# A change to a kernel

A Trainium2 kernel in raw Bass. Each change is traced through the code before it is run; then its result is given, and at the end why.

## The inputs

From the reference program:

~~~python
kernel_name = 'mk_gnn_preln_d2_gnn_r8_e4f5ab'
~~~

The reference program's inputs, by name, type and shape:

~~~text
x: float32 [6250, 96]
src: int32 [106250]
dst: int32 [106250]
L0_gnn_qW: float32 [96, 96]
L0_gnn_kW: float32 [96, 96]
L0_gnn_vW: float32 [96, 96]
L1_gnn_W_gcn: float32 [96, 96]
L1_gnn_b_gcn: float32 [96]
L1_gnn_W_lin: float32 [96, 96]
L1_gnn_b_lin: float32 [96]
~~~

## The kernel

This version passes the check below. Parts that the changes do not touch are left out, as marked.

~~~python
from contextlib import ExitStack
import concourse.bass as bass
from concourse import mybir
ALU = mybir.AluOpType
ACT = mybir.ActivationFunctionType
AX = mybir.AxisListType
F32 = mybir.dt.float32
BF16 = mybir.dt.bfloat16
I32 = mybir.dt.int32
U8 = mybir.dt.uint8
P = 128
HEADS = 4
EPS = 1e-5
CLIP = 10.0
GRP = 4
# ... lines 16 to 22 stand in the diff
    def __call__(self, ins):
        ins.then_inc(self.sem, 1)
        self.n += 1
    def wait(self, but=0):
        if self.n > but:
            self.eng.wait_ge(self.sem, self.n - but)
    def link(self, ins):
        self(ins)
        self.wait()
def gnn_kernel(nc, x, src, dst, qW, kW, vW, W_gcn, b_gcn, W_lin, b_lin, out):
    N, D = x.shape
    E = src.shape[0]
    DH = D // HEADS
    MSG = D + HEADS
    NB = -(-N // P)
    NS = NB + 1
    FULL = N // P
    REST = N - FULL * P
    NCOL = -(-E // (P * TPI)) * TPI
    LAST = E - (P - 1) * NCOL
    PAD_KEY = NB * P
    NT = -(-((E + NB * (P - 1)) // P) // TPI) * TPI
    NTP = NT + TPI
    GROUPS = NT // P + 1
    TAIL = NT - (GROUPS - 1) * P
    HT = NTP // 2
    ITERS = NT // TPI
    LANE = 1024
    HALF = LANE // 2
# ... lines 52 to 61 stand in the diff
    assert NS == 5 * PER and PER == 2 * UNIT
    BACK = P * NCOL // LANE
    ctx = ExitStack()
    with ctx:
        def sb(name, shape, dt=F32):
            return ctx.enter_context(nc.sbuf_tensor(name, shape, dt))
        def ps(name):
            return ctx.enter_context(nc.psum_tensor(name, [P, 512], F32))
        def sem(name):
# ... lines 71 to 76 stand in the diff
        Q = sb("Q", [P, NS, D])
        T1 = sb("T1", [P, NS, D])
        sums = sb("sums", [P, NS, MSG])
        G = sb("G", [P, NS, D])
        gf = G[:, :, :].rearrange("p b d -> p (b d)")
        back_pair = gf[:, 0:2 * LANE].bitcast(I32).rearrange("p (c k) -> p c k", k=2)
        nxt_i = gf[:, 2 * LANE:2 * LANE + NCOL].bitcast(I32)
        sign_out = gf[:, 2 * LANE + NCOL:2 * LANE + 2 * NCOL].bitcast(BF16).rearrange("p (k c) -> p k c", k=2)
        src_i = sb("src_i", [P, NCOL], I32)
        dst_i = sb("dst_i", [P, NCOL], I32)
        bkt_b = sb("bkt_b", [P, NT], BF16)
        low_b = sb("low_b", [P, NT], BF16)
        pair1 = sb("pair1", [P, NCOL, 2], I32)
# ... lines 90 to 98 stand in the diff
        over = sb("over", [P, 2, NB])
        rows = sb("rows", [P, GROUPS, 2 * P], I32)
        rows_f = sb("rows_f", [P, 2 * P])
# ... lines 102 to 113 stand in the diff
        iota_n = sb("iota_n", [P, P])
        iota_b = sb("iota_b", [P, P], BF16)
        diff = sb("diff", [P, P])
        ident = sb("ident", [P, P])
        ident_b = sb("ident_b", [P, P], BF16)
        ones = sb("ones", [P, P])
        zero_b = sb("zero_b", [P, P], BF16)
# ... lines 121 to 137 stand in the diff
        var = sb("var", [P, NS])
        rstd = sb("rstd", [P, NS])
# ... lines 140 to 159 left out
        psA = [ps("psA0"), ps("psA1")]
        psB = [ps("psB0"), ps("psB1")]
        turned_hot = [psA[n][:, 0:GRP * P // 2].bitcast(BF16) for n in range(2)]
# ... lines 163 to 168 stand in the diff
        s_pads = sem("pads_set")
# ... lines 170 to 175 stand in the diff
        s_begun = sem("begun_made")
        s_tile = sem("tile_data_on_pe")
        s_tiled = sem("tile_data_kept")
        s_vf = sem("vector_chain_unsorted")
        s_stat = sem("inverse_roots0")
# ... lines 181 to 189 left out
        s_lane = [[sem(f"lane_done{k}{h}") for h in range(2)] for k in range(2)]
        s_plain = [[sem(f"signs_off{k}{h}") for h in range(2)] for k in range(2)]
        s_turn = [[sem(f"sort_turned{k}{h}") for h in range(2)] for k in range(2)]
# ... lines 193 to 200 stand in the diff
        s_root = [sem("root0"), sem("root1")]
# ... lines 202 to 213 left out
        s_rows = sem("rows_loaded")
# ... lines 215 to 217 left out
        s_edge0 = sem("edges0_unpacked")
# ... lines 219 to 231 left out
        s_msg = sem("messages_made")
# ... lines 233 to 241 left out
        def wide(t, b0, b1):
            return t[:, b0:b1].rearrange("p (b a) -> p b a", a=1).to_broadcast([P, b1 - b0, D])
        block = ctx.enter_context(nc.Block())
        @block.sync
        def _(sp):
# ... lines 247 to 256 left out
            def store_table(k, table):
                blocks = table.rearrange("(b p) w -> p b w", p=P)
                with sp.Fori(0, NS // PER) as i:
                    for u in range(2):
                        sp.wait_ge(s_pkv[k], i * PER + (u + 1) * UNIT)
                        at = i * PER + u * UNIT
                        sp.dma_start(blocks[:, bass.ds(at, UNIT), :],
# ... lines 264 to 269 stand in the diff
                full = min(b1, FULL)
                sp.dma_start(out[b0 * P:full * P, :].rearrange("(b p) d -> p b d", p=P), T1[:, b0:full, :]).then_inc(s_out, 16)
            sp.dma_start(out[FULL * P:N, :], T1[0:REST, FULL, :]).then_inc(s_out, 16)
            sp.wait_ge(s_out, 16 * (len(CHUNKS) + 1))
        @block.gpsimd
        def _(pool):
            nc.gpsimd.iota(iota_t, [[1, NTP]], base=0, channel_multiplier=0,
                           allow_small_or_imprecise_dtypes=True).then_inc(s_iota, 1)
            nc.gpsimd.iota(iota_n[:], [[1, P]], base=0, channel_multiplier=0,
                           allow_small_or_imprecise_dtypes=True).then_inc(s_iota, 1)
            nc.gpsimd.iota(diff[:], [[1, P]], base=0, channel_multiplier=-1,
# ... lines 281 to 296 stand in the diff
                        pool.wait_ge(s_idx[k], i * GPI + (g + 1))
                        if not first:
                            pool.wait_ge(free, i * GPI + (g + 1 - GPI))
                        pool.sem_inc(s_pool, 1)
                        for j in range(GRP):
                            n = g * GRP + j
                            nc.gpsimd.indirect_dma_start(
                                out=got[:, n, 0:width], out_offset=None, in_=table,
                                in_offset=bass.IndirectOffsetOnAxis(ap=idx_ring[:, n:n + 1], axis=0)).then_inc(s_got[k][g], 16)
                one(0, True)
                if after_first:
                    after_first()
                with pool.Fori(1, ITERS) as i:
                    one(i, False)
            def stage_tiles(k):
                def one(i, first):
                    for u in range(2):
# ... lines 314 to 316 left out
                        if not first:
                            pool.wait_ge(s_pT[k], i * PER + ((u + 1) * UNIT - PER))
                            pool.sem_inc(s_pool, 1)
                        nc.gpsimd.tensor_copy(stage[:, u, :, :].rearrange("p b d -> p (b d)"),
                                              H[:, bass.ds(i * PER + u * UNIT, UNIT), :].rearrange("p b d -> p (b d)")
                                              ).then_inc(s_pstage[k], 1)
# ... lines 323 to 328 stand in the diff
            nc.gpsimd.tensor_scalar(H[:, :, :], H[:, :, :], 0.0, None, ALU.max).then_inc(s_act[0], 1)
# ... lines 330 to 338 stand in the diff
            gathers(1, g_table, D, s_part[1])
            for n, (b0, b1) in enumerate(CHUNKS):
                pool.wait_ge(s_mish, n + 1)
                nc.gpsimd.tensor_tensor(T1[:, b0:b1, :], T1[:, b0:b1, :], X[:, b0:b1, :], ALU.add).then_inc(s_fin, 1)
        @block.scalar
        def _(act):
# ... lines 345 to 352 left out
            def root_of(k, n):
                cut = bass.ds(n * PER, PER) if k else slice(0, NS)
                act.wait_ge(s_var[k], n + 1)
                nc.scalar.activation(rstd[:, cut], var[:, cut], ACT.Sqrt).then_inc(s_root[k], 1)
# ... lines 357 to 363 stand in the diff
                    for h in range(2):
                        cut = slice(h * HALF, (h + 1) * HALF)
                        act.wait_ge(s_lane[k][h], s + 1)
                        nc.scalar.activation(plain[:, cut], keys[0][:, cut], ACT.Copy,
                                             scale=signs[:, s:s + 1]).then_inc(s_plain[k][h], 1)
                    for h in range(2):
                        cut = slice(h * HALF, (h + 1) * HALF)
                        act.wait_ge(s_back[k][h], s + 1)
# ... lines 372 to 378 stand in the diff
                        act.wait_ge(s_pmm[k], b - 1)
                    nc.scalar.copy(hT[:, j % 2, :], psA[j % 2][0:D, 0:P]).then_inc(s_phT[k], 1)
                def products(b, j, i, first):
                    bank = psB[j % 2]
                    act.wait_ge(s_pmm[k], b + 1)
                    nc.scalar.copy(Q[:, bass.ds(b, 1), :].rearrange("p a d -> p (a d)"),
                                   bank[:, D:2 * D] if k else bank[:, 0:D]).then_inc(s_pq[k], 1)
                    if k == 0:
                        if j % UNIT == 0 and not first:
                            act.wait_ge(s_tab[k][j // UNIT], i * 16)
                        nc.scalar.copy(kv_stage[:, j, :], bank[:, D:3 * D]).then_inc(s_pkv[k], 1)
                    else:
                        nc.scalar.activation(G[:, bass.ds(b, 1), :].rearrange("p a d -> p (a d)"), bank[:, 0:D], ACT.Copy,
                                             scale=dinv[:, bass.ds(b, 1)]).then_inc(s_pkv[k], 1)
                def chunk(i, first=False, last=False):
                    keep_turned(i * PER, 0, first)
                    for j in range(PER):
                        if j + 1 < PER:
                            keep_turned(i * PER + (j + 1), j + 1, first)
# ... lines 398 to 415 stand in the diff
                sort_turns(0, lambda s: None)
                act.wait_ge(s_pair, 2)
                act.dma_start(list1[0:BACK * LANE, :].rearrange("(p c) k -> p (c k)", p=BACK),
                              back_pair[0:BACK, :, :].rearrange("p c k -> p (c k)")).then_inc(s_list1, 16)
            with act.Else():
# ... lines 421 to 435 stand in the diff
                for g in range(GPI):
# ... lines 437 to 462 left out
            with act.Fori(1, ITERS) as i:
                attention(i, False)
            act.wait_ge(s_degr, 1)
            nc.scalar.activation(root[:], deg[:], ACT.Sqrt).then_inc(s_degroot, 1)
# ... lines 467 to 473 stand in the diff
            with act.Fori(0, ITERS) as i:
# ... lines 475 to 477 left out
            for n, (b0, b1) in enumerate(CHUNKS):
                act.wait_ge(s_y, n + 1)
                nc.scalar.activation(H[:, b0:b1, :], G[:, b0:b1, :], ACT.Exp).then_inc(s_ye, 1)
# ... lines 481 to 490 stand in the diff
                        for n in range(TURNS):
                            c = h * HALF + n * P
                            mm = nc.tensor.transpose(psA[h][:, n:P * TURNS:TURNS], plain[:, c:c + P], ident[:])
                        mm.then_inc(s_turn[k][h], 1)
                    for h in range(2):
                        pe.wait_ge(s_cross[k][h], s + 1)
                        for n in range(TURNS):
# ... lines 498 to 513 stand in the diff
                    if not (first and j < 2):
                        pe.wait_ge(s_phT[k], b - 1)
                    nc.tensor.transpose(psA[j % 2][0:D, 0:P], stage[:, j // UNIT, j % UNIT, :], ident[:]).then_inc(s_pT[k], 1)
                def chunk(i, first):
                    turn(i * PER, 0, i, first)
                    for j in range(PER):
                        b = i * PER + j
                        if j + 1 < PER:
                            turn(b + 1, j + 1, i, first)
                        pe.wait_ge(s_phT[k], b + 1)
                        if not (first and j < 2):
# ... lines 525 to 554 stand in the diff
                    mm = nc.tensor.transpose(turned_hot[g % 2][:, j * P:(j + 1) * P], hot_b[:, g, j, :], ident_b[:])
                mm.then_inc(s_hotp, 1)
# ... lines 557 to 567 left out
            def attention(i, first):
                buckets = load_buckets(i * TPI + (LEAD + GRP), TPI)
                for g in range(GPI):
# ... lines 571 to 589 left out
                    mm.then_inc(s_part[0], 1)
            pe.wait_ge(s_tiled, 1)
# ... lines 592 to 594 left out
            queries(0, load_buckets(LEAD, GRP), 0)
# ... lines 596 to 602 stand in the diff
                if g >= 2:
                    pe.wait_ge(s_rowk, g - 1)
                nc.tensor.transpose(psA[g % 2][:, 0:T], rows_f[0:T, 0:2 * P:2], ident[0:T, 0:T])
                nc.tensor.transpose(psA[g % 2][:, P:P + T], rows_f[0:T, 1:2 * P:2],
                                    ident[0:T, 0:T]).then_inc(s_rowT, 1)
# ... lines 608 to 623 left out
        def _(dve):
# ... lines 625 to 627 left out
            nc.vector.memset(X[:, FULL:NS, :], 0.0)
            nc.vector.memset(ones[:], 1.0)
# ... lines 630 to 659 stand in the diff
                    if after:
# ... lines 661 to 682 left out
                for lev in range(1, IN_LANE):
                    start = max(ready)
                    ready = [start, start]
                    for e in reversed(range(lev)):
# ... lines 687 to 692 stand in the diff
                ready = [c.n, c.n]
                for s in range(ACROSS + 1):
# ... lines 695 to 720 left out
                    for e, h in steps:
                        src_b = (start_at + (IN_LANE - 2 - e)) % 2
                        cut = slice(h * HALF, (h + 1) * HALF)
                        assert e > 0 or src_b == 1
# ... lines 725 to 756 stand in the diff
                v.link(nc.vector.tensor_scalar(mean[:, cut], mean[:, cut], 1.0 / D, None, ALU.mult))
                return nc.vector.tensor_tensor(H[:, cut, :], X[:, cut, :], wide(mean, b0, b1), ALU.subtract)
            def variance(k, b0, b1):
                cut = slice(b0, b1)
                v.link(nc.vector.tensor_reduce(var[:, cut], T1[:, cut, :], AX.X, ALU.add))
                nc.vector.tensor_scalar(var[:, cut], var[:, cut], 1.0 / D, EPS, ALU.mult, ALU.add).then_inc(s_var[k], 1)
            def inverse_root(k, b0, b1, n=0):
                dve.wait_ge(s_root[k], n + 1)
                return nc.vector.reciprocal(rstd[:, b0:b1], rstd[:, b0:b1])
            dve.wait_ge(s_edges, 16 * 6)
# ... lines 767 to 837 stand in the diff
                    T = P if g < GROUPS - 1 else TAIL
                    if g < GROUPS:
                        if g >= 1:
                            dve.wait_ge(s_rowT, g)
                        nc.vector.tensor_copy(rows_f[0:T, :], rows[0:T, g, :]).then_inc(s_rowf, 1)
                    if g >= 1:
                        T = P if g - 1 < GROUPS - 1 else TAIL
# ... lines 845 to 1023 left out
~~~

## The check

Each version is built for the chip and then run in the instruction-level simulator with its race detector on. The run must end, and the outputs must be finite and agree with the reference within bounds. A version can fail by a data race, a semaphore race, a deadlock, NaN or inf, wrong values, a read of memory that it has not written, or a refusal by the build. The simulator fills memory that was never written with NaN and refuses most reads of bytes that still belong to an earlier tile.

## Change 1, to the kernel above

~~~diff
--- before.py
+++ after.py
@@ -16,7 +16,9 @@
 GPI = 4
 LEAD = 2 * GRP
 TPI = GRP * GPI
-PARTNER_BITS, LOW_BITS, BUCKET_AT, NORMAL_BIT = 13, 7, 21, 27
+NODE_BITS, NORMAL_BIT = 13, 27
+LOW_BITS = 7
+ANY_NODE = (1 << NODE_BITS) - 1
 class Chain:
     def __init__(self, eng, sem):
         self.eng, self.sem, self.n = eng, sem, 0
@@ -52,10 +54,12 @@
     IN_LANE = LANE.bit_length() - 1
     ACROSS = P.bit_length() - 1
     TURNS = HALF // P
-    NEVER = (1 << NORMAL_BIT) | (NB << BUCKET_AT) | (1 << (PARTNER_BITS + LOW_BITS))
-    assert 0 < LAST <= NCOL and HT <= 512 and 0 < TAIL < P and NCOL <= NT
-    assert NCOL + NB <= LANE and NT <= LANE and NS * P <= 1 << PARTNER_BITS and NS < 64
-    assert GROUPS * P <= NTP and P * NCOL % LANE == 0
+    NEVER = (1 << NORMAL_BIT) | (ANY_NODE << NODE_BITS)
+    SIDE = 64
+    FIRST_ROWS = 4
+    assert 0 < LAST <= NCOL and HT + 2 * GROUPS <= 512 and 0 < TAIL < P and NCOL <= NT
+    assert NCOL <= LANE and NS * P <= ANY_NODE and NS < SIDE and -(-E // P) + NB - 1 <= NT
+    assert GROUPS * P <= NTP and P * NCOL % LANE == 0 and FIRST_ROWS < GROUPS <= 2 * FIRST_ROWS
     PER = NS // 5
     UNIT = PER // 2
     CHUNKS = [(b, b + PER) for b in range(0, NS, PER)]
@@ -71,6 +75,7 @@
             return ctx.enter_context(nc.semaphore(name))
         kv_table = nc.dram_tensor("kv_table", [NS * P, 2 * D], F32, kind="Internal").ap()
         g_table = nc.dram_tensor("g_table", [NS * P, D], F32, kind="Internal").ap()
+        list0 = nc.dram_tensor("list0", [P * NCOL], I32, kind="Internal").ap()
         list1 = nc.dram_tensor("list1", [P * NCOL, 2], I32, kind="Internal").ap()
         X = sb("X", [P, NS, D])
         H = sb("H", [P, NS, D])
@@ -90,9 +95,7 @@
         t1f = T1[:, :, :].rearrange("p b d -> p (b d)")
         keys = [t1f[:, n * LANE:(n + 1) * LANE] for n in range(2)]
         plain = t1f[:, 2 * LANE:3 * LANE]
-        pads_i = sb("pads_i", [P, NB], I32)
-        pad_on = sb("pad_on", [P, NB], I32)
-        lane_i = sb("lane_i", [P, NB], I32)
+        lane_i = sb("lane_i", [P, 1], I32)
         signs = sb("signs", [P, ACROSS + 1])
         sign_i = sb("sign_i", [P, ACROSS + 1], I32)
         bounds = sb("bounds", [P, NB])
@@ -102,12 +105,12 @@
         key_l = sb("key_l", [P, NTP])
         partner = sb("partner", [P, NTP], I32)
         base1 = sb("base1", [P, NTP])
-        packed = sb("packed", [P, NT], I32)
+        node_i = sb("node_i", [P, NT], I32)
         tile_b0 = sb("tile_b0", [1, LEAD + NTP], I32)
         tile_b1 = sb("tile_b1", [1, LEAD + NTP], I32)
         tile_iota = sb("tile_iota", [P, GROUPS])
-        tile_row = sb("tile_row", [P, GROUPS])
-        tile_row_i = sb("tile_row_i", [P, GROUPS], I32)
+        tile_row = sb("tile_row", [P, 2, GROUPS])
+        tile_row_i = sb("tile_row_i", [P, 2, GROUPS], I32)
         sums_flat = sums[:, :, :].rearrange("p b m -> p (b m)")
         iota_t = sums_flat[:, 0:NTP]
         begun = sums_flat[:, NTP:2 * NTP]
@@ -121,17 +124,15 @@
         qkv_w = sb("qkv_w", [D, 3 * D])
         gl_w = sb("gl_w", [D, 2 * D])
         bias2 = sb("bias2", [P, 2, D])
-        above = sb("above", [P, NS + 1])
-        n_all = sb("n_all", [P, NS])
-        n_tile = sb("n_tile", [P, NS])
-        n_tile_i = sb("n_tile_i", [P, NS], I32)
-        tile_end = sb("tile_end", [P, NS])
-        first_row = sb("first_row", [P, NS + 1])
-        next_row = sb("next_row", [P, NS + 1])
-        start_i = sb("start_i", [P, NS + 1], I32)
-        shift = sb("shift", [P, NS])
-        cols = sb("cols", [NS, 2])
-        need = sb("need", [P, NB])
+        above = sb("above", [P, 2, NS + 1])
+        n_all = sb("n_all", [P, 2, NS])
+        n_tile = sb("n_tile", [P, 2, NS])
+        first_row = sb("first_row", [P, 2, NS + 1])
+        next_row = sb("next_row", [P, 2, NS + 1])
+        start_i = sb("start_i", [P, 2, NS + 1], I32)
+        tile_end = sb("tile_end", [P, 2, SIDE])
+        shift = sb("shift", [P, 2, SIDE])
+        cols = sb("cols", [P, 2])
         flag = sb("flag", [P, 2])
         flag_i = sb("flag_i", [1, 1], I32)
         mean = sb("mean", [P, NS])
@@ -163,6 +164,7 @@
         psC = [ps("psC0"), ps("psC1")]
         psD = ps("psD")
         psE = ps("psE")
+        bucket_ps = [psC, [psD, psE]]
         s_edges = sem("edges_loaded")
         s_x = sem("x_loaded")
         s_w = sem("weights_loaded")
@@ -170,6 +172,12 @@
         s_iota = sem("iota_made")
         s_const = sem("constants_made")
         s_a = sem("counts_made")
+        s_rowidx = sem("tile_rows_made")
+        s_list0 = sem("list0_written")
+        s_rows0 = [sem("rows0_loaded_a"), sem("rows0_loaded_b")]
+        s_turned0 = sem("rows0_turned")
+        s_chain_rows = sem("tile_rows_float")
+        s_pln = sem("layer_norm0_chain")
         s_above = sem("counts_on_pe")
         s_cols = sem("rows_for_columns")
         s_colT = sem("columns_turned")
@@ -193,8 +201,6 @@
         s_cross = [[sem(f"cross_done{k}{h}") for h in range(2)] for k in range(2)]
         s_back = [[sem(f"sort_back{k}{h}") for h in range(2)] for k in range(2)]
         s_signed = [[sem(f"signs_on{k}{h}") for h in range(2)] for k in range(2)]
-        s_final = sem("sorted_turned")
-        s_packed = sem("sorted_kept")
         s_pair = sem("pairs_made")
         s_list1 = sem("list1_written")
         s_var = [sem("variance0"), sem("variance1")]
@@ -264,6 +270,11 @@
                                      G[:, bass.ds(at, UNIT), :] if k else
                                      kv_stage[:, u * UNIT:(u + 1) * UNIT, :]).then_inc(s_tab[k][u], 16)
             store_table(0, kv_table)
+            for h in range(2):
+                sp.wait_ge(s_lane[1][h], ACROSS + 1)
+                cut = slice(h * HALF, (h + 1) * HALF)
+                sp.dma_start(list0.rearrange("(p c) -> p c", c=LANE)[:, cut],
+                             keys[0][0:BACK, cut].bitcast(I32)).then_inc(s_list0, 16)
             store_table(1, g_table)
             for n, (b0, b1) in enumerate(CHUNKS):
                 sp.wait_ge(s_fin, n + 1)
@@ -281,16 +292,19 @@
                            allow_small_or_imprecise_dtypes=True).then_inc(s_iota, 1)
             nc.gpsimd.iota(tile_iota[:], [[P, GROUPS]], base=0, channel_multiplier=1,
                            allow_small_or_imprecise_dtypes=True).then_inc(s_iota, 1)
-            nc.gpsimd.iota(pads_i[:], [[1, NB]], base=0, channel_multiplier=0).then_inc(s_iota, 1)
-            nc.gpsimd.iota(lane_i[:], [[0, NB]], base=0, channel_multiplier=1).then_inc(s_iota, 1)
-            def gather_lists():
-                pool.wait_ge(s_list1, 16)
-                pool.wait_ge(s_tiled, 1)
+            nc.gpsimd.iota(lane_i[:], [[0, 1]], base=0, channel_multiplier=1).then_inc(s_iota, 1)
+            def gather_list(k):
+                pool.wait_ge(s_rowidx, 1)
                 for g in range(GROUPS):
                     T = P if g < GROUPS - 1 else TAIL
                     nc.gpsimd.indirect_dma_start(
-                        out=rows[0:T, g, :], out_offset=None, in_=list1.rearrange("(r l) k -> r (l k)", l=P),
-                        in_offset=bass.IndirectOffsetOnAxis(ap=tile_row_i[0:T, g:g + 1], axis=0)).then_inc(s_rows, 16)
+                        out=rows[0:T, g, :] if k else rows[0:T, g, 0:P], out_offset=None,
+                        in_=list1.rearrange("(r l) k -> r (l k)", l=P) if k else list0.rearrange("(r l) -> r l", l=P),
+                        in_offset=bass.IndirectOffsetOnAxis(ap=tile_row_i[0:T, k, g:g + 1], axis=0)
+                    ).then_inc(s_rows if k else s_rows0[g // FIRST_ROWS], 16)
+            def gather_list1():
+                pool.wait_ge(s_list1, 16)
+                gather_list(1)
             def gathers(k, table, width, free, after_first=None):
                 def one(i, first):
                     for g in range(GPI):
@@ -323,6 +337,24 @@
                 one(0, True)
                 with pool.Fori(1, NS // PER) as i:
                     one(i, False)
+            pool.wait_ge(s_x, 32)
+            chain = Chain(pool, s_pln)
+            def row_sums(total, values):
+                n, at = D // 2, values
+                while n > 3:
+                    chain.link(nc.gpsimd.tensor_tensor(Q[:, :, 0:n], at[:, :, 0:n], at[:, :, n:2 * n], ALU.add))
+                    n, at = n // 2, Q
+                chain.link(nc.gpsimd.tensor_tensor(Q[:, :, 0:3], Q[:, :, 0:3], Q[:, :, 3:6], ALU.add))
+                column = total[:].rearrange("p (b a) -> p b a", a=1)
+                chain.link(nc.gpsimd.tensor_tensor(column, Q[:, :, 0:1], Q[:, :, 1:2], ALU.add))
+                chain.link(nc.gpsimd.tensor_tensor(column, column, Q[:, :, 2:3], ALU.add))
+            assert D == 96
+            row_sums(mean, X)
+            chain.link(nc.gpsimd.tensor_scalar(mean[:], mean[:], 1.0 / D, None, ALU.mult))
+            chain.link(nc.gpsimd.tensor_tensor(H[:, :, :], X[:, :, :], wide(mean, 0, NS), ALU.subtract))
+            chain.link(nc.gpsimd.tensor_tensor(Q[:, :, :], H[:, :, :], H[:, :, :], ALU.mult))
+            row_sums(var, Q)
+            nc.gpsimd.tensor_scalar(var[:], var[:], 1.0 / D, EPS, ALU.mult, ALU.add).then_inc(s_var[0], 1)
             pool.wait_ge(s_stat, 1)
             nc.gpsimd.tensor_tensor(H[:, :, :], H[:, :, :], wide(rstd, 0, NS), ALU.mult).then_inc(s_scaled, 1)
             pool.wait_ge(s_scaled, 1)
@@ -330,9 +362,11 @@
             pool.wait_ge(s_act[0], 1)
             stage_tiles(0)
             nc.gpsimd.tensor_tensor(X[:, :, :], X[:, :, :], H[:, :, :], ALU.add).then_inc(s_xh, 1)
+            pool.wait_ge(s_list0, 32)
+            gather_list(0)
             for h in range(2):
                 pool.wait_ge(s_tab[0][h], 16 * (NS // PER))
-            gathers(0, kv_table, 2 * D, s_msg, gather_lists)
+            gathers(0, kv_table, 2 * D, s_msg, gather_list1)
             stage_tiles(1)
             for h in range(2):
                 pool.wait_ge(s_tab[1][h], 16 * (NS // PER))
@@ -357,7 +391,7 @@
             def count_above(k, key_i, buckets):
                 for b in buckets:
                     a.wait(1)
-                    a(nc.scalar.activation(sign_out[:, b % 2, :], key_i[:], ACT.Sign, bias=bounds[:, b:b + 1],
+                    a(nc.scalar.activation(sign_out[:, a.n % 2, :], key_i[:], ACT.Sign, bias=bounds[:, b:b + 1],
                                            accum_out=over[:, k, b:b + 1]))
             def sort_turns(k, between):
                 for s in range(ACROSS):
@@ -372,7 +406,7 @@
                         nc.scalar.activation(keys[0][:, cut], psB[h][:, :], ACT.Copy,
                                              scale=signs[:, s + 1:s + 2]).then_inc(s_signed[k][h], 1)
                     between(s)
-            def project(k):
+            def projection(k):
                 def keep_turned(b, j, first):
                     act.wait_ge(s_pT[k], b + 1)
                     if not (first and j < 2):
@@ -398,18 +432,16 @@
                         products(i * PER + j, j, i, first)
                         if k and j == UNIT and not last:
                             root_of(1, i + 1)
-                chunk(0, first=True)
-                with act.Fori(1, NS // PER - 1) as i:
-                    chunk(i)
-                chunk(NS // PER - 1, last=True)
+                return chunk
             def feed(k, i, g):
                 nc.scalar.copy(idx_ring[:, g * GRP:(g + 1) * GRP],
                                partner[:, bass.ds(i * TPI + g * GRP, GRP)]).then_inc(s_idx[k], 1)
             act.wait_ge(s_const, 1)
             act.wait_ge(s_edges, 16 * 6)
-            count_above(0, src_i, range(NB // 2))
+            count_above(0, src_i, range(NB))
+            early = NB // 2
+            count_above(1, dst_i, range(early))
             root_of(0, 0)
-            count_above(0, src_i, range(NB // 2, NB))
             act.wait_ge(s_flag, 1)
             unsorted = act.value_load(flag_i[0:1, 0:1], min_val=0, max_val=1)
             with act.If(unsorted > 0):
@@ -421,15 +453,14 @@
                 act.wait_ge(s_pair, 1)
                 act.dma_start(list1[0:P * NCOL, :].rearrange("(p c) k -> p (c k)", p=P),
                               pair1[:, :, :].rearrange("p c k -> p (c k)")).then_inc(s_list1, 16)
-            project(0)
-            sort_turns(1, lambda s: count_above(1, dst_i, range(s * NB // ACROSS, (s + 1) * NB // ACROSS)))
-            for h in range(2):
-                act.wait_ge(s_final, h + 1)
-                rows_used = NT // (2 * TURNS)
-                nc.scalar.copy(
-                    packed[:].bitcast(F32).rearrange("l (p n) -> l p n", n=2 * TURNS)[:, :, h * TURNS:(h + 1) * TURNS],
-                    psA[h][:, :].rearrange("l (p n) -> l p n", n=TURNS)[:, 0:rows_used, :]).then_inc(s_packed, 1)
-            act.wait_ge(s_edge0, 1)
+            project_chunk = projection(0)
+            def between(s):
+                if s < len(CHUNKS):
+                    project_chunk(s, s == 0)
+                    count_above(1, dst_i, range(early + s * (NB - early) // len(CHUNKS),
+                                                early + (s + 1) * (NB - early) // len(CHUNKS)))
+            sort_turns(1, between)
+            act.wait_ge(s_edge0, 2)
             for g in range(GPI):
                 feed(0, 0, g)
             def attention(i, first):
@@ -467,7 +498,11 @@
             root_of(1, 0)
             act.wait_ge(s_dinv, 1)
             act.wait_ge(s_list1, 16)
-            project(1)
+            project_chunk = projection(1)
+            project_chunk(0, first=True)
+            with act.Fori(1, len(CHUNKS) - 1) as i:
+                project_chunk(i)
+            project_chunk(len(CHUNKS) - 1, last=True)
             act.wait_ge(s_rowk, GROUPS)
             for g in range(GPI):
                 feed(1, 0, g)
@@ -481,10 +516,7 @@
         @block.tensor
         def _(pe):
             pe.wait_ge(s_const, 1)
-            def above_bounds(k):
-                pe.wait_ge(s_a, (k + 1) * NB)
-                nc.tensor.matmul((psE if k else psC[0])[:, 0:NB], ones[:], over[:, k, :], start=True, stop=True).then_inc(s_above, 1)
-            def sort_turns(k):
+            def sort_turns(k, between):
                 for s in range(ACROSS):
                     for h in range(2):
                         pe.wait_ge(s_plain[k][h], s + 1)
@@ -498,16 +530,16 @@
                             mm = nc.tensor.transpose(psB[h][:, n * P:(n + 1) * P], turned[0][:, h, n:P * TURNS:TURNS],
                                                      ident[:])
                         mm.then_inc(s_back[k][h], 1)
+                    between(s)
             pe.wait_ge(s_flagd, 1)
             nc.tensor.matmul(psD[:, 0:1], ones[:], flag[:, 0:1], start=True, stop=True).then_inc(s_flagp, 1)
-            above_bounds(0)
             pe.wait_ge(s_flag, 1)
             unsorted = pe.value_load(flag_i[0:1, 0:1], min_val=0, max_val=1)
             with pe.If(unsorted > 0):
-                sort_turns(0)
+                sort_turns(0, lambda s: None)
             with pe.Else():
                 pe.wait_ge(s_flag, 1)
-            def project(k, weights, width):
+            def projection(k, weights, width):
                 def turn(b, j, i, first):
                     if j % UNIT == 0:
                         pe.wait_ge(s_pstage[k], i * 2 + (j // UNIT + 1))
@@ -525,30 +557,42 @@
                             pe.wait_ge(s_pkv[k], b - 1)
                         nc.tensor.matmul(psB[j % 2][:, 0:width], hT[:, j % 2, :], weights[:, 0:width],
                                          start=True, stop=True).then_inc(s_pmm[k], 1)
-                chunk(0, True)
-                with pe.Fori(1, NS // PER) as i:
-                    chunk(i, False)
+                return chunk
             pe.wait_ge(s_w, 16 * 7)
-            project(0, qkv_w, 3 * D)
-            sort_turns(1)
-            above_bounds(1)
+            project_chunk = projection(0, qkv_w, 3 * D)
+            def between(s):
+                if s < len(CHUNKS):
+                    project_chunk(s, s == 0)
+                if s == len(CHUNKS) - 1:
+                    pe.wait_ge(s_a, 2 * NB)
+                    nc.tensor.matmul(psE[:, 0:2 * NB], ones[:], over[:, :, :].rearrange("p k b -> p (k b)"),
+                                     start=True, stop=True).then_inc(s_above, 1)
+                if s == len(CHUNKS):
+                    pe.wait_ge(s_cols, 2)
+                    nc.tensor.transpose(psE[:, P:2 * P], tile_end[:, :, :].rearrange("p k b -> p (k b)"), ident[:])
+                    nc.tensor.transpose(psE[:, 2 * P:3 * P], shift[:, :, :].rearrange("p k b -> p (k b)"),
+                                        ident[:]).then_inc(s_colT, 1)
+                if s == len(CHUNKS) + 1:
+                    pe.wait_ge(s_begun, 1)
+                    for k in range(2):
+                        side = slice(k * SIDE, k * SIDE + NB)
+                        for m in range(2):
+                            nc.tensor.matmul(bucket_ps[k][m][:, 0:HT], ones[side, :], begun[side, m * HT:(m + 1) * HT],
+                                             start=True, stop=True)
+                        for g in range(GROUPS):
+                            mm = nc.tensor.matmul(psC[0][:, HT + k * GROUPS + g:HT + k * GROUPS + g + 1],
+                                                  begun[side, g * P:(g + 1) * P], cols[side, 1:2], start=True, stop=True)
+                    mm.then_inc(s_tile, 1)
+            assert len(CHUNKS) + 1 < ACROSS
+            sort_turns(1, between)
             for h in range(2):
-                pe.wait_ge(s_lane[1][h], ACROSS + 1)
-                for n in range(TURNS):
-                    c = h * HALF + n * P
-                    mm = nc.tensor.transpose(psA[h][:, n:P * TURNS:TURNS], keys[0][:, c:c + P], ident[:])
-                mm.then_inc(s_final, 1)
-            pe.wait_ge(s_cols, 1)
-            nc.tensor.transpose(psE[0:NS, 128:256], tile_end[:], ident[:])
-            nc.tensor.transpose(psE[0:NS, 256:384], shift[:], ident[:]).then_inc(s_colT, 1)
-            pe.wait_ge(s_begun, 1)
-            for m in range(2):
-                nc.tensor.matmul(psC[m][:, 0:HT], ones[0:NB, :], begun[0:NB, m * HT:(m + 1) * HT],
-                                 start=True, stop=True)
-            for g in range(GROUPS):
-                mm = nc.tensor.matmul(psD[:, g:g + 1], begun[0:NB, g * P:(g + 1) * P], cols[0:NB, 1:2],
-                                      start=True, stop=True)
-            mm.then_inc(s_tile, 1)
+                n_rows = FIRST_ROWS if h == 0 else GROUPS - FIRST_ROWS
+                pe.wait_ge(s_rows0[h], 16 * n_rows)
+                for n in range(n_rows):
+                    g = h * FIRST_ROWS + n
+                    T = P if g < GROUPS - 1 else TAIL
+                    mm = nc.tensor.transpose(psA[h][:, n * P:n * P + T], rows[0:T, g, 0:P].bitcast(F32), ident[0:T, 0:T])
+                mm.then_inc(s_turned0, 1)
             def turn_hot(g, G0):
                 pe.wait_ge(s_hot[0], G0 + 1)
                 for j in range(GRP):
@@ -596,7 +640,10 @@
             attention(0, True)
             with pe.Fori(1, ITERS) as i:
                 attention(i, False)
-            project(1, gl_w, 2 * D)
+            project_chunk = projection(1, gl_w, 2 * D)
+            project_chunk(0, True)
+            with pe.Fori(1, len(CHUNKS)) as i:
+                project_chunk(i, False)
             for g in range(GROUPS):
                 T = P if g < GROUPS - 1 else TAIL
                 pe.wait_ge(s_rowf, g + 1)
@@ -630,30 +677,25 @@
             nc.vector.memset(zero_b[:], 0.0).then_inc(s_pads, 1)
             nc.vector.memset(bkt_b[:, NCOL:NT], 63.0)
             v.link(nc.vector.memset(low_b[:, NCOL:NT], 255.0))
-            dve.wait_ge(s_iota, 6)
+            dve.wait_ge(s_iota, 5)
             nc.vector.tensor_scalar(ident[:], diff[:], 0.0, None, ALU.is_equal)
             nc.vector.tensor_scalar(ident_b[:], diff[:], 0.0, None, ALU.is_equal)
             nc.vector.tensor_copy(iota_b[:], iota_n[:])
             for lev in range(ACROSS + 1):
-                nc.vector.tensor_scalar(sign_i[:, lev:lev + 1], lane_i[:, 0:1], lev, 1, ALU.arith_shift_right, ALU.bitwise_and)
-            v.link(nc.vector.tensor_scalar(pads_i[:], pads_i[:], BUCKET_AT, NEVER & ~(63 << BUCKET_AT),
-                                           ALU.logical_shift_left, ALU.bitwise_or))
+                ins = nc.vector.tensor_scalar(sign_i[:, lev:lev + 1], lane_i[:, 0:1], lev, 1, ALU.arith_shift_right,
+                                              ALU.bitwise_and)
+            v.link(ins)
             v.link(nc.vector.tensor_scalar(signs[:], sign_i[:], 2.0, -1.0, ALU.mult, ALU.add))
             v.link(nc.vector.memset(signs[:, ACROSS:ACROSS + 1], 1.0))
             nc.vector.tensor_scalar(bounds[:], iota_n[:, 0:NB], -float(P), 0.5 - P, ALU.mult, ALU.add).then_inc(s_const, 1)
             dve.wait_ge(s_const, 1)
             def pack(key, partner_of):
                 ki = keys[0].bitcast(I32)
-                kj = keys[1].bitcast(I32)
-                v.link(nc.vector.memset(ki[:, NCOL:LANE], NEVER))
-                v.link(nc.vector.tensor_scalar(kj[:, 0:NCOL], key[:], LOW_BITS, BUCKET_AT,
-                                               ALU.logical_shift_right, ALU.logical_shift_left))
-                v.link(nc.vector.tensor_scalar(ki[:, 0:NCOL], key[:], P - 1, PARTNER_BITS,
-                                               ALU.bitwise_and, ALU.logical_shift_left))
-                v.link(nc.vector.tensor_tensor(kj[:, 0:NCOL], kj[:, 0:NCOL], partner_of[:], ALU.bitwise_or))
-                v.link(nc.vector.tensor_tensor(ki[:, 0:NCOL], ki[:, 0:NCOL], kj[:, 0:NCOL], ALU.bitwise_or))
-                v.link(nc.vector.tensor_scalar(ki[:, 0:NCOL], ki[:, 0:NCOL], 1 << NORMAL_BIT, None, ALU.bitwise_or))
-            def sort(k):
+                nc.vector.memset(ki[:, NCOL:LANE], NEVER)
+                v.link(nc.vector.tensor_scalar(ki[:, 0:NCOL], key[:], NODE_BITS, 1 << NORMAL_BIT,
+                                               ALU.logical_shift_left, ALU.bitwise_or))
+                v.link(nc.vector.tensor_tensor(ki[:, 0:NCOL], ki[:, 0:NCOL], partner_of[:], ALU.bitwise_or))
+            def sort(k, between):
                 c = Chain(dve, s_chain[k])
                 at = 0
                 def order(src_ap, dst_ap, k_, outer, descending, after, upper=None, done=None):
@@ -687,6 +729,7 @@
                         for d in range(2):
                             ready[d] = order(keys[at], keys[1 - at], 1 << e, 1 << lev, 1 - d, ready[d])
                         at = 1 - at
+                between(-1)
                 dve.wait_ge(s_chain[k], max(ready))
                 c(nc.vector.tensor_scalar(keys[1 - at], keys[at], signs[:, 0:1], None, ALU.mult))
                 at = 1 - at
@@ -725,32 +768,34 @@
                         ready[h] = order(keys[src_b][:, cut], keys[1 - src_b][:, cut], 1 << e, 0, None, ready[h],
                                          done=None if e else s_lane[k][h])
                     at = 0
-            def edges_above(k):
-                dve.wait_ge(s_above, k + 1)
-                v.link(nc.vector.memset(above[:], 0.0))
-                v.link(nc.vector.memset(above[:, 0:1], float(P * NCOL)))
-                v.link(nc.vector.tensor_scalar(above[:, 1:NS], (psE if k else psC[0])[:, 0:NB], 0.5, 0.5 * P * NCOL, ALU.mult, ALU.add))
-                v.link(nc.vector.tensor_tensor(n_all[:], above[:, 0:NS], above[:, 1:NS + 1], ALU.subtract))
-            def padding_needed():
-                edges_above(0)
-                v.link(nc.vector.tensor_scalar(n_tile_i[:], n_all[:], float(P - 1), None, ALU.add))
-                v.link(nc.vector.tensor_scalar(n_tile_i[:], n_tile_i[:], LOW_BITS, None, ALU.arith_shift_right))
-                v.link(nc.vector.tensor_copy(n_tile[:], n_tile_i[:]))
-                v.link(nc.vector.scalar_tensor_tensor(out=need[:], in0=n_tile[:, 0:NB], scalar=float(P), in1=n_all[:, 0:NB],
-                                                      op0=ALU.mult, op1=ALU.subtract))
+                    between(s)
             def shared_rows():
-                edges_above(1)
-                v.link(nc.vector.tensor_scalar(above[:], above[:], -1.0, float(P * NCOL), ALU.mult, ALU.add))
+                dve.wait_ge(s_above, 1)
+                for t in (tile_end, shift):
+                    nc.vector.memset(t[:, :, :], 0.0)
+                v.link(nc.vector.memset(above[:, :, :], 0.0))
+                v.link(nc.vector.memset(above[:, :, 0:1], float(P * NCOL)))
+                v.link(nc.vector.tensor_scalar(above[:, :, 1:NS], psE[:, 0:2 * NB].rearrange("p (k b) -> p k b", k=2),
+                                               0.5, 0.5 * P * NCOL, ALU.mult, ALU.add))
+                v.link(nc.vector.tensor_tensor(n_all[:, :, :], above[:, :, 0:NS], above[:, :, 1:NS + 1], ALU.subtract))
+                v.link(nc.vector.tensor_scalar(above[:, :, :], above[:, :, :], -1.0, float(P * NCOL), ALU.mult, ALU.add))
                 for out_t, add in ((first_row, 0.0), (next_row, float(P - 1))):
-                    v.link(nc.vector.tensor_scalar(start_i[:], above[:], add, None, ALU.add))
-                    v.link(nc.vector.tensor_scalar(start_i[:], start_i[:], LOW_BITS, None, ALU.arith_shift_right))
-                    v.link(nc.vector.tensor_copy(out_t[:], start_i[:]))
-                v.link(nc.vector.tensor_tensor(n_tile[:], next_row[:, 1:NS + 1], first_row[:, 0:NS], ALU.subtract))
-                v.link(nc.vector.scalar_tensor_tensor(out=n_tile[:], in0=n_all[:], scalar=0.0, in1=n_tile[:],
-                                                      op0=ALU.is_gt, op1=ALU.mult))
-                v.link(nc.vector.tensor_tensor(shift[:], first_row[:, 1:NS + 1], first_row[:, 0:NS], ALU.subtract))
-                v.link(nc.vector.tensor_tensor(shift[:], shift[:], n_tile[:], ALU.subtract))
-                nc.vector.tensor_tensor_scan(tile_end[:], ones[:, 0:NS], n_tile[:], 0.0, ALU.mult, ALU.add).then_inc(s_cols, 1)
+                    v.link(nc.vector.tensor_scalar(start_i[:, :, :], above[:, :, :], add, None, ALU.add))
+                    v.link(nc.vector.tensor_scalar(start_i[:, :, :], start_i[:, :, :], LOW_BITS, None, ALU.arith_shift_right))
+                    v.link(nc.vector.tensor_copy(out_t[:, :, :], start_i[:, :, :]))
+                v.link(nc.vector.tensor_tensor(n_tile[:, :, :], next_row[:, :, 1:NS + 1], first_row[:, :, 0:NS], ALU.subtract))
+                v.link(nc.vector.scalar_tensor_tensor(out=n_tile[:, :, :], in0=n_all[:, :, :], scalar=0.0,
+                                                      in1=n_tile[:, :, :], op0=ALU.is_gt, op1=ALU.mult))
+                v.link(nc.vector.tensor_tensor(shift[:, :, 0:NS], first_row[:, :, 1:NS + 1], first_row[:, :, 0:NS], ALU.subtract))
+                v.link(nc.vector.tensor_tensor(shift[:, :, 0:NS], shift[:, :, 0:NS], n_tile[:, :, :], ALU.subtract))
+                for k in range(2):
+                    nc.vector.tensor_tensor_scan(tile_end[:, k, 0:NS], ones[:, 0:NS], n_tile[:, k, :], 0.0,
+                                                 ALU.mult, ALU.add).then_inc(s_cols, 1)
+            def buckets_begun():
+                dve.wait_ge(s_colT, 1)
+                v.link(nc.vector.tensor_copy(cols[:, 0:1], psE[:, P:P + 1]))
+                v.link(nc.vector.tensor_copy(cols[:, 1:2], psE[:, 2 * P:2 * P + 1]))
+                nc.vector.tensor_scalar(begun, iota_t, cols[:, 0:1], None, ALU.is_ge).then_inc(s_begun, 1)
             def mean_off(b0, b1):
                 cut = slice(b0, b1)
                 v.link(nc.vector.tensor_reduce(mean[:, cut], X[:, cut, :], AX.X, ALU.add))
@@ -767,71 +812,72 @@
             di = gotf[:, 0:LANE].bitcast(I32)
             dj = gotf[:, LANE:2 * LANE].bitcast(I32)
             v.link(nc.vector.tensor_scalar(di[:, 0:NCOL], dst_i[:], LOW_BITS, None, ALU.arith_shift_right))
-            v.link(nc.vector.tensor_copy(bkt_b[:, 0:NCOL], di[:, 0:NCOL]))
             v.link(nc.vector.tensor_scalar(nxt_i, nxt_i, LOW_BITS, None, ALU.arith_shift_right))
             v.link(nc.vector.tensor_tensor(dj[:, 0:NCOL], di[:, 0:NCOL], nxt_i, ALU.is_gt))
             nc.vector.tensor_reduce(flag[:, 0:1], dj[:, 0:NCOL], AX.X, ALU.add).then_inc(s_flagd, 1)
-            v.link(nc.vector.tensor_scalar(di[:, 0:NCOL], dst_i[:], P - 1, None, ALU.bitwise_and))
-            v.link(nc.vector.tensor_copy(low_b[:, 0:NCOL], di[:, 0:NCOL]))
             nc.vector.tensor_copy(pair1[:, :, 0], dst_i[:])
             nc.vector.tensor_copy(pair1[:, :, 1], src_i[:]).then_inc(s_pair, 1)
             dve.wait_ge(s_flagp, 1)
             nc.vector.tensor_scalar(flag_i[:], psD[0:1, 0:1], 1.0, None, ALU.min).then_inc(s_flag, 1)
-            dve.wait_ge(s_x, 32)
-            v.link(mean_off(0, NS))
-            v.link(nc.vector.tensor_tensor(T1[:, :, :], H[:, :, :], H[:, :, :], ALU.mult))
-            variance(0, 0, NS)
-            inverse_root(0, 0, NS).then_inc(s_stat, 1)
             dve.wait_ge(s_flag, 1)
             unsorted = dve.value_load(flag_i[0:1, 0:1], min_val=0, max_val=1)
             v0 = v
             with dve.If(unsorted > 0):
                 v = Chain(dve, s_vf)
                 pack(dst_i, src_i)
-                sort(0)
+                sort(0, lambda s: None)
                 for h in range(2):
                     dve.wait_ge(s_lane[0][h], ACROSS + 1)
-                ki, kj = keys[0].bitcast(I32), keys[1].bitcast(I32)
-                v.link(nc.vector.tensor_scalar(back_pair[:, :, 1], ki, (1 << PARTNER_BITS) - 1, None, ALU.bitwise_and))
-                v.link(nc.vector.tensor_scalar(kj, ki, BUCKET_AT, 63, ALU.logical_shift_right, ALU.bitwise_and))
-                v.link(nc.vector.tensor_scalar(kj, kj, LOW_BITS, None, ALU.logical_shift_left))
-                v.link(nc.vector.tensor_scalar(ki, ki, PARTNER_BITS, P - 1, ALU.logical_shift_right, ALU.bitwise_and))
-                nc.vector.tensor_tensor(back_pair[:, :, 0], ki, kj, ALU.bitwise_or).then_inc(s_pair, 1)
+                ki = keys[0].bitcast(I32)
+                nc.vector.tensor_scalar(back_pair[:, :, 1], ki, ANY_NODE, None, ALU.bitwise_and)
+                nc.vector.tensor_scalar(back_pair[:, :, 0], ki, NODE_BITS, ANY_NODE,
+                                        ALU.logical_shift_right, ALU.bitwise_and).then_inc(s_pair, 1)
                 dve.wait_ge(s_pair, 2)
             with dve.Else():
                 dve.wait_ge(s_flag, 1)
             v = v0
             pack(src_i, dst_i)
-            padding_needed()
-            v.link(nc.vector.tensor_tensor(pad_on[:], need[:], lane_i[:], ALU.is_gt))
-            v.link(nc.vector.copy_predicated(keys[0][:, NCOL:NCOL + NB], pad_on[:], pads_i[:].bitcast(F32)))
-            sort(1)
-            shared_rows()
-            dve.wait_ge(s_packed, 2)
-            nc.vector.tensor_scalar(partner[:, 0:NT], packed[:], (1 << PARTNER_BITS) - 1, None, ALU.bitwise_and)
-            nc.vector.memset(partner[:, NT:NTP], 0)
-            v.link(nc.vector.tensor_scalar(tile_b0[:, LEAD:LEAD + NT], packed[0:1, :], BUCKET_AT, 63,
-                                           ALU.logical_shift_right, ALU.bitwise_and))
+            def between(s):
+                if s < 0:
+                    inverse_root(0, 0, NS).then_inc(s_stat, 1)
+                if s == len(CHUNKS):
+                    shared_rows()
+                if s == len(CHUNKS) + 1:
+                    buckets_begun()
+            sort(1, between)
+            dve.wait_ge(s_tile, 1)
+            for k in range(2):
+                nc.vector.tensor_tensor(tile_row[:, k, :], psC[0][:, HT + k * GROUPS:HT + (k + 1) * GROUPS],
+                                        tile_iota[:], ALU.add).then_inc(s_chain_rows, 1)
+            dve.wait_ge(s_chain_rows, 2)
+            nc.vector.tensor_scalar(tile_row_i[:, :, :], tile_row[:, :, :], float(NCOL - 1), None, ALU.min
+                                    ).then_inc(s_rowidx, 1)
             nc.vector.memset(tile_b0[:, 0:LEAD], NB)
             nc.vector.memset(tile_b1[:, 0:LEAD], NB)
-            nc.vector.memset(tile_b0[:, LEAD + NT:LEAD + NTP], NB)
-            v.link(nc.vector.tensor_scalar(packed[:], packed[:], PARTNER_BITS, 2 * P - 1,
-                                           ALU.logical_shift_right, ALU.bitwise_and))
-            v.link(nc.vector.tensor_copy(key_l[:, 0:NT], packed[:]))
-            nc.vector.memset(key_l[:, NT:NTP], float(2 * P)).then_inc(s_edge0, 1)
-            dve.wait_ge(s_colT, 1)
-            v.link(nc.vector.tensor_copy(cols[:, 0:1], psE[0:NS, 128:129]))
-            v.link(nc.vector.tensor_copy(cols[:, 1:2], psE[0:NS, 256:257]))
-            nc.vector.tensor_scalar(begun[0:NS, :], iota_t[0:NS, :], cols[:, 0:1], None, ALU.is_ge).then_inc(s_begun, 1)
-            dve.wait_ge(s_tile, 1)
             for m in range(2):
                 half = slice(m * HT, (m + 1) * HT)
-                nc.vector.tensor_scalar(base1[:, half], psC[m][:, 0:HT], float(P), None, ALU.mult)
-                nc.vector.tensor_copy(tile_b1[:, LEAD + m * HT:LEAD + (m + 1) * HT], psC[m][0:1, 0:HT])
-            v.link(nc.vector.tensor_tensor(tile_row[:], psD[:, 0:GROUPS], tile_iota[:], ALU.add))
-            nc.vector.tensor_scalar(tile_row_i[:], tile_row[:], float(NCOL - 1), None, ALU.min).then_inc(s_tiled, 1)
+                nc.vector.tensor_scalar(key_l[:, half], psC[m][:, 0:HT], -float(P), None, ALU.mult)
+                nc.vector.tensor_scalar(base1[:, half], bucket_ps[1][m][:, 0:HT], float(P), None, ALU.mult)
+                nc.vector.tensor_copy(tile_b0[:, LEAD + m * HT:LEAD + (m + 1) * HT], psC[m][0:1, 0:HT])
+                ins = nc.vector.tensor_copy(tile_b1[:, LEAD + m * HT:LEAD + (m + 1) * HT], bucket_ps[1][m][0:1, 0:HT])
+            ins.then_inc(s_tiled, 1)
             dve.wait_ge(s_tiled, 1)
+            v.link(nc.vector.tensor_scalar(di[:, 0:NCOL], dst_i[:], LOW_BITS, None, ALU.arith_shift_right))
+            v.link(nc.vector.tensor_copy(bkt_b[:, 0:NCOL], di[:, 0:NCOL]))
+            v.link(nc.vector.tensor_scalar(di[:, 0:NCOL], dst_i[:], P - 1, None, ALU.bitwise_and))
+            v.link(nc.vector.tensor_copy(low_b[:, 0:NCOL], di[:, 0:NCOL]))
+            nc.vector.memset(partner[:, NT:NTP], 0)
+            nc.vector.memset(key_l[:, NT:NTP], float(2 * P))
             nc.vector.memset(sums[:, :, :], 0.0).then_inc(s_add[0], 1)
+            for h in range(2):
+                at = slice(h * FIRST_ROWS * P, min((h + 1) * FIRST_ROWS * P, NT))
+                turned_keys = psA[h][:, 0:at.stop - at.start].bitcast(I32)
+                dve.wait_ge(s_turned0, h + 1)
+                nc.vector.tensor_scalar(partner[:, at], turned_keys, ANY_NODE, None, ALU.bitwise_and)
+                v.link(nc.vector.tensor_scalar(node_i[:, at], turned_keys, NODE_BITS, ANY_NODE,
+                                               ALU.logical_shift_right, ALU.bitwise_and))
+                nc.vector.tensor_tensor(key_l[:, at], key_l[:, at], node_i[:, at], ALU.add).then_inc(s_edge0, 1)
+            dve.wait_ge(s_edge0, 2)
             def keep_rows(base):
                 dve.wait_ge(s_rows, 16 * GROUPS)
                 for g in range(GROUPS + 1):
~~~

### Trace

1. Hunks in order.
- Constants: `NODE_BITS` 13, `NORMAL_BIT` 27, `ANY_NODE` 8191, new `NEVER`, `SIDE`=64, `FIRST_ROWS`=4.
- Memory: DRAM `list0`; pad buffers dropped; `node_i` replaces `packed`; row tables gain a side dimension.
- PSUM: `bucket_ps`=[psC,[psD,psE]].
- Semaphores: `s_rowidx`, `s_list0`, `s_rows0`, `s_turned0`, `s_chain_rows`, `s_pln` added; `s_final`, `s_packed` gone.
- SP: stores `keys[0]` to `list0`.
- Pool: one iota fewer, `gather_list(k)`, layer norm 0 moved here.
- ACT and PE: projection 0 chunks interleaved with sort turns; counts and row tables inside `between`.
- DVE: new `pack`, `shared_rows` for both sides, `buckets_begun`, later unpacking.

2. Key format. `pack` builds (key<<13) | partner | (1<<27). Key and partner are at most 8191, so the fields are bits 13–25 and 0–12. Bits 23–30 read as an fp32 exponent of 16 to 23: normal and positive, ordered as integers. `NEVER` is 0x0BFFE000, 15 significant bits, so exact in fp32. It sorts above `PAD_KEY`, as `NS * P <= ANY_NODE` holds. The unpack `>>13 & 8191` drops bit 27 (then at 14). The format is sound.

3. Iotas. Old count six, including `pads_i` and `lane_i`; five remain and the wait is 5.

4. Pool layer norm. Does it see the zeroed X tail? `pool.wait_ge(s_x, 32)` covers both loads; the loads' own wait on the memset lies in left-out lines, and the tail load had to follow that memset already. Widths: n=48, 24, 12, 6, then 0:3 plus 3:6, then three columns. That sums 96. Each step of the chain before the last, the in-place scaling of `var`, is linked, which meets the Trainium skill's warning (GPSIMD reference) that consecutive Pool instructions do not order the cores. Q is next written by ACT in `products`, after PE, after `s_pstage`, after this chain. All operands are SBUF.

5. Root cycle? ACT: counts, then `root_of(0, 0)` needs `s_var[0]` from Pool, which needs only X. DVE `between(-1)` needs `s_root[0]`; Pool then gets `s_stat`. ACT needs `s_flag` only after the root, and DVE gives it earlier. No cycle.

6. Counts. ACT makes NB for side 0, NB//2 for side 1, then the five `between` slices end at early+(NB-early)=NB. Total 2*NB, which PE awaits. `sign_out` slot is `a.n % 2` with `a.wait(1)`, so the slot's previous writer is finished, also across the odd seam.

7. Interleaving, step s=0. PE turns into psA, DVE crosses, PE waits both `s_cross`, writes psB, then chunk 0. Does its transpose into psA hit a DVE read? `s_cross` for both halves follows those reads. Does its matmul into psB hit ACT's signed copy? PE waits `s_phT` b+1, which ACT raises only after both signed copies. At s=1 PE rewrites psA after `s_plain` 2, which ACT raises after its chunk's psA and psB reads. s=4 is the same with b=4*PER; chunk arguments are plain integers and `first` is true only at s=0. kv_stage reuse still waits `s_tab` i*16, which SP serves in its first `store_table`.

8. Late waits. DVE ends loop s with `s_lane` s+1, then `between(s)`. At 5 it waits `s_above`, which PE gives in its `between(4)`: needs only step-4 work and ACT's counts. PE `between(5)` needs `s_cols` 2, raised by the two scans. DVE `between(6)` needs `s_colT`, from PE `between(5)`. PE `between(6)` needs `s_begun`. DVE's loop 7 needs nothing from PE's `between(6)`, and awaits `s_tile` only after the sort. No cycle.

9. psE contents. Columns 0:2*NB (NB<63, so under 128) are read before `s_cols`. Columns 128 and 256 are read by linked copies before `s_begun`. Only then does PE overwrite 0:HT. psD's flag column was read before `s_flag`. HT+2*GROUPS fits 512 by the assert. `tile_end` and `shift` are memset whole, so the 128x128 transposes read no unwritten words. Closed.

10. Two row tiles. `side` for k=1 starts at partition 64 with NB rows, a legal start. The `g` matmuls of k=0 and of k=1 both write psC[0], from different row tiles. The Trainium skill (PSUM page) says different row tiles may not access one bank at the same time. Between them sit two k=1 matmuls of HT columns, into psD and psE, and matmuls start and complete in program order. The k=1 writes into psC[0] come behind those on the same rows, so the k=0 writes have drained. Physical overlap is not shown; a strict checker remains a small risk.

11. Row tables. Partition k*64+b holds `tile_end`; begun sums over b<NB give the tile's bucket. Foreign keys in a shared row give `key_l` = node - 128*bucket outside 0..127, matching nothing in a 0..127 comparison. Number of tiles: the assert `-(-E // P) + NB - 1 <= NT` covers sharing. Spare tiles count NB buckets and land in the dump block. `tile_row_i` is capped at NCOL-1, the last row of `list0`.

12. `list0`. BACK = P*NCOL/LANE lanes times 1024 fill it exactly. The final order writes `keys[0]` with `s_lane[1][h]` at ACROSS+1=8; signs for that level are 1.0. Two DMAs share `s_list0`, and the wait is for all 32. T1 stays unmodified until long after DVE has seen `s_turned0`, which descends from that wait.

13. Gathers. `s_rows0` gets four and GROUPS-4 increments of 16; PE waits exactly these. psA[1] receives NT-512 columns, and DVE reads that width. List1 overwrites `rows` after `one(0, True)`, which waited `s_idx`, from ACT after `s_edge0` 2, from DVE after both PE turns. Safe.

14. DVE tail. `s_tiled` sits on the last read of psC, psD, psE. `key_l` half writes precede the NT:NTP memset in the same queue and the tile adds after `dve.wait_ge(s_tiled, 1)`. `di` scratch in the gather ring is finished before `s_edge0`, hence before Pool's gathers write it. `bkt_b` and `low_b` are now late; their readers are in left-out lines, with first hot tiles made after `s_edge0`.

15. Aliases. `begun` is now written on all partitions while the sort still runs. Whether sort scratch `turned` shares those bytes is in left-out lines 140 to 159. `iota_t` beside it had to survive the sort before; nothing printed overlaps.

16. Weighing. No printed line yields a race, cycle or wrong value. Remaining risks: psC[0] written from two row tiles (step 10) and hidden aliases. The riskiest new access is the projection's psB write inside the sort, closed by `pe.wait_ge(s_phT[k], b + 1)`. The forecast is a pass.

Verdict before the run: it passes the check (chance of passing: 79 in 100).

### Result

The version failed with a data race.

~~~text
PsumBankConflict: PSUM bank conflict (core 0): PE WRITE(psC0) and the earlier PE WRITE(psC0) both use PSUM bank 4, partitions 0-31, and nothing orders them: the earlier instruction is PE instruction #225 and engine PE is only synchronized with PE instructions through #208. PSUM collision: two Tensor Engine matmuls from different row tiles (stationary operands at SBUF partitions 0 and 64, tiling mode 64x128) write the same PSUM bank quadrant (partitions 0-127 and 0-127) without ordering. The PE array runs different row tiles of one tiling mode concurrently; on trn2 this is NRT error 1004 (PSUM_COLLISION) at 4 or more fp32 columns per matmul and silently wrong sums at 1-2 columns.
Prior Instruction I-2380 :  PE Matmult out=[dt.float32@psC0_set+454:[[512, 128], [1, 1]]] in=[dt.float32@cols_set+1:[[2, 49], [1, 1]], dt.float32@sums_set+1664:[[5000, 49], [1, 128]]] start_tensor_calc=True stop_tensor_calc=True tile_size=(64, 128) tile_position=(0, 0) 
Current Instruction I-2383 :  PE Matmult out=[dt.float32@psC0_set+455:[[512, 128], [1, 1]]] in=[dt.float32@cols_set+129:[[2, 49], [1, 1]], dt.float32@sums_set+320896:[[5000, 49], [1, 128]]] start_tensor_calc=True stop_tensor_calc=True tile_size=(64, 128) tile_position=(64, 0) 
Prior Instruction Traceback:
  File 
~~~

## Why change 1 failed

Another version passed the same check. Against the failing version:

~~~diff
--- before.py
+++ after.py
@@ -57,7 +57,7 @@
     NEVER = (1 << NORMAL_BIT) | (ANY_NODE << NODE_BITS)
     SIDE = 64
     FIRST_ROWS = 4
-    assert 0 < LAST <= NCOL and HT + 2 * GROUPS <= 512 and 0 < TAIL < P and NCOL <= NT
+    assert 0 < LAST <= NCOL and HT + GROUPS <= 512 and 0 < TAIL < P and NCOL <= NT
     assert NCOL <= LANE and NS * P <= ANY_NODE and NS < SIDE and -(-E // P) + NB - 1 <= NT
     assert GROUPS * P <= NTP and P * NCOL % LANE == 0 and FIRST_ROWS < GROUPS <= 2 * FIRST_ROWS
     PER = NS // 5
@@ -580,7 +580,7 @@
                             nc.tensor.matmul(bucket_ps[k][m][:, 0:HT], ones[side, :], begun[side, m * HT:(m + 1) * HT],
                                              start=True, stop=True)
                         for g in range(GROUPS):
-                            mm = nc.tensor.matmul(psC[0][:, HT + k * GROUPS + g:HT + k * GROUPS + g + 1],
+                            mm = nc.tensor.matmul(bucket_ps[k][0][:, HT + g:HT + g + 1],
                                                   begun[side, g * P:(g + 1) * P], cols[side, 1:2], start=True, stop=True)
                     mm.then_inc(s_tile, 1)
             assert len(CHUNKS) + 1 < ACROSS
@@ -847,7 +847,7 @@
             sort(1, between)
             dve.wait_ge(s_tile, 1)
             for k in range(2):
-                nc.vector.tensor_tensor(tile_row[:, k, :], psC[0][:, HT + k * GROUPS:HT + (k + 1) * GROUPS],
+                nc.vector.tensor_tensor(tile_row[:, k, :], bucket_ps[k][0][:, HT:HT + GROUPS],
                                         tile_iota[:], ALU.add).then_inc(s_chain_rows, 1)
             dve.wait_ge(s_chain_rows, 2)
             nc.vector.tensor_scalar(tile_row_i[:, :, :], tile_row[:, :, :], float(NCOL - 1), None, ALU.min
~~~

With `side = slice(k * SIDE, k * SIDE + NB)`, the k=0 matmuls take their stationary operand from partition 0 and the k=1 matmuls from partition 64. The message gives them tiles (0, 0) and (64, 0) in 64x128 mode: two row tiles. Both sides' `g` loops write `psC[0][:, HT + k * GROUPS + g:...]`. The named pair writes columns 454 and 455 of psC0, that is the last k=0 column and the first k=1 column. On PE only `mm.then_inc(s_tile, 1)` follows, after everything, and no wait stands between the sides. The checker has PE synchronized through #208 and the earlier write is #225.

The deciding rule stands in the message and in the Trainium skill's PSUM page: different row tiles may not access one bank at the same time, and software must order them.

The repair writes `bucket_ps[k][0][:, HT + g:HT + g + 1]`, so k=0 uses psC and k=1 uses psD and psE. The DVE read follows suit. No bank is then shared by the two row tiles, which cures the conflict.

A chip may be exposed too: these writes are one column wide, where, if they overlap, the message and the skill page give silently wrong sums. Whether the writes would really overlap, with two HT-column matmuls between them, is not run.

The trace in hindsight. Step 10 found the exact pair of row tiles in psC[0] and cited the rule, then closed it with "so the k=0 writes have drained". It assumed that program order, plus two k=1 matmuls into psD and psE, orders writes of different row tiles. The PSUM page says software must ensure the synchronization, and the printed block has no wait between the sides; that showed the fault. Step 16 then listed it only as a remaining risk and said that no printed line yields a race, which is false.

The trace named no second fault.

To carry over. When matmuls of one block take stationary operands from different start partitions (here 0 and 64) in one tiling mode, list the PSUM bank quadrants that each writes and require separate bank quadrants, or a wait that covers the earlier write or an explicit drain between the row tiles; queue order and intervening matmuls do not count as ordering for the checker.
